# A change to a kernel

A Trainium2 kernel in raw Bass. Each change is traced through the code before it is run; then its result is given, and at the end why.

## The inputs

From the reference program:

~~~python
kernel_name = 'mk_macaron_d1_jaxref_r4_09c233'
~~~

The reference program's inputs, by name, type and shape:

~~~text
L0_attn_hidden: float32 [2, 4096, 256]
L0_attn_Wq: float32 [256, 256]
L0_attn_Wk: float32 [256, 256]
L0_attn_Wv: float32 [256, 256]
L0_attn_conv_q: float32 [256, 4]
L0_attn_conv_k: float32 [256, 4]
L0_attn_conv_v: float32 [256, 4]
L0_attn_Wb: float32 [16, 256]
L0_attn_Wa: float32 [16, 256]
L0_attn_A_log: float32 [16]
L0_attn_dt_bias: float32 [16]
L0_attn_Wg: float32 [256, 256]
L0_attn_norm_w: float32 [16]
L0_attn_Wo: float32 [256, 256]
L0_ffn_W_r: float32 [256, 256]
L0_ffn_W_k: float32 [256, 256]
L0_ffn_W_v: float32 [256, 256]
L0_ffn_mu_r: float32 [256]
L0_ffn_mu_k: float32 [256]
~~~

## The kernel

This version passes the check below. Parts that the changes do not touch are left out, as marked.

~~~python
from contextlib import ExitStack
import numpy as np
import concourse.bass as bass
from concourse import mybir
F32 = mybir.dt.float32
ACT = mybir.ActivationFunctionType
ALU = mybir.AluOpType
AX_X = mybir.AxisListType.X
B, SEQ, H, NH = 2, 4096, 256, 16
D = H // NH
C = 16
KC = 4
P = 128
TG = 128
GROUPS = SEQ // TG
M = H // P
HB = B * TG
# ... lines 18 to 30 stand in the diff
            return ctx.enter_context(nc.sbuf_tensor(name, shape, dt))
        def sem(name):
# ... lines 33 to 38 left out
        headp = sb("headp", [P, 4 + 2 * BH])
# ... lines 40 to 49 stand in the diff
        XN = [sb(f"XN{i}", [P, B * H]) for i in range(2)]
        XT = [sb(f"XT{i}", [P, M * B, 1 + TG]) for i in range(2)]
        YT = sb("YT", [P, M, B, CT + TG])
        XK = [sb(f"XK{i}", [P, COLS]) for i in range(2)]
        XR = [sb(f"XR{i}", [P, COLS]) for i in range(2)]
        KA, R = XK, XR
        CV = [sb(f"CV{i}", [P, COLS]) for i in range(3)]
# ... lines 57 to 91 stand in the diff
        rstd = sb("rstd", [P, 3, B])
# ... lines 93 to 99 left out
        GB = sb("GB", [P, COLS])
# ... lines 101 to 106 stand in the diff
        names = ("weights_in x_in out_stored zeroed setup_act setup_vec "
                 "stats1 rstd1 xn1 xt1_ps xt1 xk1 xr1 k1_ps r1_ps relu1 th1 ka1 v1_ps x1 "
# ... lines 109 to 117 stand in the diff
        def vw(ap, *dims):
# ... lines 119 to 136 stand in the diff
            def __init__(self, eng, semaphore):
                self.eng, self.sem, self.k = eng, semaphore, 0
            def done(self, ins):
                ins.then_inc(self.sem, 1)
                self.k += 1
            def settle(self):
                self.eng.wait_ge(self.sem, self.k)
        def on(segment, g, *args):
            if 0 <= g < GROUPS:
                segment(g, *args)
        block = ctx.enter_context(nc.Block())
        @block.sync
        def _(sp_):
            n_in = 0
            for n, ap in wts.items():
                sp_.dma_start(w[n][:], ap.rearrange("(k p) d -> p k d", p=P)).then_inc(s["weights_in"], 16)
# ... lines 153 to 213 stand in the diff
            def turn(src, signal):
                for k in range(M):
                    for b in range(B):
                        last = nc.tensor.transpose(ps[:, (k * B + b) * P:(k * B + b + 1) * P],
                                                   src[:, b * H + k * P:b * H + (k + 1) * P], ident)
                last.then_inc(signal, 1)
# ... lines 220 to 225 left out
            def rows_out(dst, wt, src, signal):
# ... lines 227 to 231 left out
                last.then_inc(signal, 1)
            def conv_cols(banks, wt, signal=None):
                for m in range(M):
                    o = banks[m] * BANK
                    for k in range(M):
                        last = mm(ps[:, o:o + B * (CT + TG)], wt[:, k, m * P:(m + 1) * P],
# ... lines 238 to 250 stand in the diff
                if g:
# ... lines 252 to 257 left out
            def ffn1_out(g):
# ... lines 259 to 264 stand in the diff
                if g >= 3:
                    pe.wait_ge(s["xt3"], g - 2)
                turn(XN[0], s["yt_ps"])
            def q_proj(g):
                pe.wait_ge(s["yt"], g + 1)
# ... lines 270 to 278 left out
            def k_proj(g):
# ... lines 280 to 283 left out
            def v_proj(g):
# ... lines 285 to 293 left out
            def square_sums(g):
                pe.wait_ge(s["cv"], g + 1)
                pe.wait_ge(s["sq_k"], g + 1)
                mm(bank(2), same_head, SQ[1][:], start=True, stop=True).then_inc(s["ssk_ps"], 1)
                pe.wait_ge(s["sq_q"], g + 1)
                mm(bank(1), same_head, SQ[0][:], start=True, stop=True).then_inc(s["ssq_ps"], 1)
# ... lines 300 to 318 stand in the diff
                pe.wait_ge(s["lb"], g + 1)
# ... lines 320 to 415 stand in the diff
                pe.wait_ge(s["x2"], g + 1)
                turn(XN[1], s["xt3_ps"])
            def ffn3_in(g):
                pe.wait_ge(s["xk3"], g + 1)
                pe.wait_ge(s["relu1"], min(g + 4, GROUPS))
                pe.wait_ge(s["rnq"], min(g + 3, GROUPS))
# ... lines 422 to 426 left out
            def ffn3_out(g):
# ... lines 428 to 433 left out
            for step in range(0, GROUPS + 3):
# ... lines 435 to 454 left out
                on(chain, c, 5)
# ... lines 456 to 484 stand in the diff
                af(rstd[:, u], lnv[:, u], ACT.Exp, scale=-0.5).then_inc(signal, 1)
# ... lines 486 to 507 left out
            def xt3(g):
# ... lines 509 to 514 left out
            def yt(g):
# ... lines 516 to 572 left out
            def beta_log(g):
                act.wait_ge(s["sz"], g + 1)
                if g:
                    act.wait_ge(s["tp"], g)
                af(packs(LB[:]), along(cz[:, BH:2 * BH]), ACT.Copy, scale=-1.0).then_inc(s["lb"], 1)
# ... lines 578 to 584 stand in the diff
                if g:
                    act.wait_ge(s["gram_used"], 4 * g)
                af(E[:], bank(4), ACT.Exp).then_inc(s["e"], 1)
            def exp_a(g):
                act.wait_ge(s["ea_ps"], g + 1)
                if g:
# ... lines 591 to 612 stand in the diff
            af(neg_a[:], a_log, ACT.Exp).then_inc(s["setup_act"], 1)
# ... lines 614 to 647 stand in the diff
            def stat1(g):
                pool.wait_ge(s["gb"], g + 1)
                if g:
                    pool.wait_ge(s["be"], g)
                tt(packs(ST[:]), packs(GB[:]), vw(after_j, [0, BH], [1, C]), ALU.mult).then_inc(s["stat1"], 1)
# ... lines 653 to 659 stand in the diff
            def square3(g):
                pool.wait_ge(s["relu3"], g + 1)
# ... lines 662 to 672 stand in the diff
                pool.wait_ge(s["gi"], g + 1)
# ... lines 674 to 688 stand in the diff
                on(g_diag, b)
# ... lines 690 to 697 left out
        def _(ve):
            tt, ts, stt = nc.vector.tensor_tensor, nc.vector.tensor_scalar, nc.vector.scalar_tensor_tensor
            own = Steps(ve, s["vec_step"])
            def chained(ins):
                own.done(ins)
                own.settle()
# ... lines 704 to 731 left out
            def norm3(g):
# ... lines 733 to 736 left out
            def mix(f, k_sig, r_sig):
# ... lines 738 to 740 left out
                for kind, dst, signal in ((1, XK, k_sig), (0, XR, r_sig)):
                    d3 = dst[f][:].rearrange("p (a t) -> p a t", t=TG)
                    for m in range(M):
                        rows = slice(m * B, (m + 1) * B)
# ... lines 745 to 768 left out
            def x2(g):
# ... lines 770 to 774 left out
            def x3(g):
# ... lines 776 to 780 left out
            def conv(i, banks, signal):
                d4 = CV[i][:].rearrange("p (m b t) -> p m b t", m=M, b=B)
                for tap in range(KC):
                    for m in range(M):
                        src = ps[:, banks[m] * BANK:banks[m] * BANK + B * (CT + TG)]
                        src = src.rearrange("p (b t) -> p b t", b=B)[:, :, tap:tap + TG]
# ... lines 787 to 804 left out
            def conv_k(g):
# ... lines 806 to 809 left out
            def conv_v(g):
                ve.wait_ge(s["v_ps"], g + 1)
                if g:
                    ve.wait_ge(s["vt"], g)
# ... lines 814 to 837 stand in the diff
            def soft2(g):
                ve.wait_ge(s["ez"], g + 1)
                ts(uz[:], ez[:], 1.0, None, ALU.add).then_inc(s["uz"], 1)
# ... lines 841 to 849 left out
                stt(cz[:], Z[:], 0.0, cz[:], ALU.max, ALU.add).then_inc(s["sz"], 1)
# ... lines 851 to 853 left out
                    ve.wait_ge(s["stat1"], g)
# ... lines 855 to 957 stand in the diff
            own.done(nc.vector.memset(YT[:, :, :, 0:CT], 0.0))
            own.done(nc.vector.memset(SA[0][:], 0.0))
            own.settle()
            ve.wait_ge(s["setup_act"], 1)
            chained(ts(neg_a[:], neg_a[:], -1.0, None, ALU.mult))
            nc.vector.memset(prod[:], 0.0).then_inc(s["zeroed"], 1)
            ve.wait_ge(s["weights_in"], 16 * N_IN)
            ve.wait_ge(s["zeroed"], N_ZERO)
            for step in range(-1, GROUPS + 3):
# ... lines 967 to 973 stand in the diff
                on(chain, c, 1)
# ... lines 975 to 983 left out
                on(chain, c, 3)
# ... lines 985 to 992 stand in the diff
                on(solve, b, 9, C - 1)
# ... lines 994 to 1015 stand in the diff
def kernel(**inputs):
# ... lines 1017 to 1021 left out
    cols = np.arange(COLS)[None, :]
# ... lines 1023 to 1029 left out
    conv_v = a["L0_attn_conv_v"][by_half]
    arrays["convw"] = np.ascontiguousarray(np.stack(
        [halves(v) for v in (a["L0_attn_conv_q"], a["L0_attn_conv_k"], conv_v)], 1))
    arrays["headp"] = np.ascontiguousarray(np.concatenate([
# ... lines 1034 to 1043 stand in the diff
    out = nc.dram_tensor("out_x", (B, SEQ, H), F32, kind="ExternalOutput").ap()
    macaron_kernel(nc, ap["x"], {n: ap[f"wT_{n}"] for n in WEIGHTS}, ap["mu"], ap["convw"], ap["wT_ab"],
                   ap["headp"], ap["consts"], ap["blocks"], out)
    r = _run(nc, [{f"in_{n}": v for n, v in arrays.items()}], core_ids=[0])
    return r.results[0]["out_x"]
~~~

## The check

Each version is built for the chip and then run in the instruction-level simulator with its race detector on. The run must end, and the outputs must be finite and agree with the reference within bounds. A version can fail by a data race, a semaphore race, a deadlock, NaN or inf, wrong values, a read of memory that it has not written, or a refusal by the build. The simulator fills memory that was never written with NaN and refuses most reads of bytes that still belong to an earlier tile. The race detector takes semaphore waits and drains, with what follows from them, as order. Queue order serves between TensorE's matmuls and transposes, except in the row-tile case below; on another engine it does not order a compute instruction's write after an earlier compute instruction's read, whatever the distance. It also counts as data races, when nothing orders them, two engines on one PSUM bank and 32-partition quadrant, reads included; two matmuls from different row tiles of one tiling mode into one bank and quadrant; and two Pool instructions in which different Q7 cores both read or both write the same 16 partitions, the cores being counted from each operand's start partition. A wait on an engine's compute instruction covers its earlier compute instructions. Most reads of SBUF or PSUM bytes last written under another tensor's name are refused, padding included.

## Change 1, to the kernel above

~~~diff
--- before.py
+++ after.py
@@ -18,13 +18,13 @@
 COLS = M * HB
 PACKS = COLS // C
 NCH = TG // C
-BN = B * NCH
 HP = P // C
 BANK = 512
 CT = KC - 1
-NX, NGS = 5, 4
+NX, NGS, NVT = 6, 4, 3
 RING = 8
-GRAM_BANKS = (5, 6, 4, 5)
+RING_BANKS = (5, 6, 4, 5)
+W = 2 * C
 def macaron_kernel(nc, x, wts, ffn_mu, convw, wab, hp, consts, blocks, out):
     with ExitStack() as ctx:
         def sb(name, shape, dt=F32):
@@ -40,10 +40,12 @@
         normw, eps5, eps6, eps6q = (headp[:, i:i + 1] for i in range(4))
         a_log, dt_b = headp[:, 4:4 + BH], headp[:, 4 + BH:4 + 2 * BH]
         neg_a = sb("neg_a", [P, BH])
-        cst = sb("cst", [P, 4, P])
-        ident, same_head, cum_i, by_i = (cst[:, i, :] for i in range(4))
+        cst = sb("cst", [P, 3, P])
+        ident, same_head, cum_i = (cst[:, i, :] for i in range(3))
         msk = sb("msk", [P, 3, C])
         after_j, upto_i, diag = msk[:, 0, :], msk[:, 1, :], msk[:, 2, :]
+        pair = sb("pair", [P, W + 2])
+        diag2, slot = pair[:, 0:W], pair[:, W:W + 2]
         t_one = sb("t_one", [P, COLS])
         X = [sb(f"X{i}", [P, B, H]) for i in range(NX)]
         GS = [sb(f"GS{i}", [P, COLS]) for i in range(NGS)]
@@ -57,35 +59,26 @@
         SQ = [sb(f"SQ{i}", [P, COLS]) for i in range(2)]
         RN = SQ
         KQI = sb("KQI", [P, 3, COLS])
-        VT = sb("VT", [P, COLS])
+        VT = [sb(f"VT{i}", [P, COLS]) for i in range(NVT)]
         E = sb("E", [P, COLS])
         EA = sb("EA", [P, COLS])
         EQ = sb("EQ", [P, COLS])
         GD = sb("GD", [P, COLS])
         BD = ST = GD
-        GI = sb("GI", [P, COLS])
+        GI2 = sb("GI2", [P, PACKS, W])
         QP = EQ
         AT = sb("AT", [P, COLS])
         A4 = sb("A4", [P, COLS])
-        T4 = sb("T4", [P, COLS])
-        TP = AT
+        TZ = sb("TZ", [P, 2, 2, C, C])
         prod = sb("prod", [P, 2 * 64])
-        KD = sb("KD", [P, COLS])
-        KP = sb("KP", [P, 2 * COLS])
-        WP = sb("WP", [P, 2 * COLS])
-        MT = sb("MT", [P, COLS])
+        K2, T2, KD2, V2, M2, S2 = (sb(n, [P, PACKS, 2, C]) for n in ("K2", "T2", "KD2", "V2", "M2", "S2"))
+        KP = sb("KP", [P, PACKS, W])
+        WP = [sb(f"WP{i}", [P, PACKS, 3 * C]) for i in range(2)]
         QE = [sb(f"QE{i}", [P, COLS]) for i in range(2)]
-        O2 = [sb(f"O2{i}", [P, COLS]) for i in range(2)]
-        BT = [sb(f"BT{i}", [P, COLS]) for i in range(2)]
         SA = [sb(f"SA{i}", [P, COLS]) for i in range(2)]
-        O = sb("O", [P, COLS])
         OSQ = sb("OSQ", [P, COLS])
-        RO, OT = OSQ, O
-        kt_sp = sb("kt_sp", [P, M, HP, HB])
-        d_sp = sb("d_sp", [P, M, HP, HB])
-        v_sp = sb("v_sp", [P, M, HP, HB])
-        m_sp = sb("m_sp", [P, M, HP, HB])
-        s_sp = sb("s_sp", [P, M, HP, HB])
+        RO = OSQ
+        OT = sb("OT", [P, COLS])
         st = sb("st", [P, 3, B, 6])
         mv = sb("mv", [P, 3, B, 2])
         lnv = sb("lnv", [P, 3, B])
@@ -101,6 +94,8 @@
         LB = A4
         be = sb("be", [P, PACKS])
         eg = sb("eg", [P, PACKS])
+        be2 = sb("be2", [P, PACKS, 2])
+        eg2 = sb("eg2", [P, PACKS, 2])
         ps = ctx.enter_context(nc.psum_tensor("ps", [P, 8 * BANK], F32))
         def bank(i):
             return ps[:, i * BANK:(i + 1) * BANK]
@@ -109,9 +104,8 @@
                  "stats2 rstd2 xn2 yt_ps yt q_ps k_ps v_ps g_ps cq ck cv z sz gb lb silu_q silu_k silu_v sq_q sq_k gs "
                  "ssq_ps ssk_ps rnq rnk khat qhat vt "
                  "nz ez uz lnu stat1 d_ps eq_ps e eq ea_ps ea em gd bd be eg qp gi t_one_in "
-                 "k_spread d_spread t_spread v_spread m_spread s_spread "
-                 "gram_ps gram_used at a4 tp t_ps wp kd_ps mt v2_ps bt o2 "
-                 "ch_ps ch_s o_ps o osq oss_ps ro ot wo_ps x2 "
+                 "k2 gram_ps gram_used a4 tp t_ps wp kd_ps mt b_ps v2 s2 "
+                 "ch_ps ch_s o_ps osq oss_ps ro ot wo_ps x2 "
                  "stats3 rstd3 xn3 xt3_ps xt3 xk3 xr3 k3_ps r3_ps relu3 th3 ka3 v3_ps x3 "
                  "act_step vec_step").split()
         s = {n: sem(n) for n in names}
@@ -119,18 +113,10 @@
             return bass.AP(tensor=ap.tensor, offset=ap.offset, ap=[list(ap.ap[0])] + [list(d) for d in dims])
         def packs(ap2):
             return ap2.rearrange("p (k c) -> p k c", c=C)
-        def turned(ap2):
-            return ap2.rearrange("p (m c k) -> p m c k", m=M, c=C)
-        def in_order(ap2):
-            return ap2.rearrange("p (m c k) -> p m k c", m=M, c=C)
-        def over_packs(ap2):
-            return vw(ap2, [0, M], [1, C], [0, BN])
         def along(ap2, n=C):
             return vw(ap2, list(ap2.ap[1]), [0, n])
-        def blk(spread, pk):
-            return spread[:, pk // BN].rearrange("p h (c k) -> p (h c) k", c=C)[:, :, pk % BN]
-        def one_pack(ap2, pk):
-            return ap2[:, (pk // BN) * HB:(pk // BN + 1) * HB].rearrange("p (c k) -> p c k", c=C)[:, :, pk % BN]
+        def over_packs(ap2):
+            return vw(ap2, [0, PACKS], list(ap2.ap[1]))
         x_v = x.rearrange("b (g p) c -> g p b c", p=P)
         o_v = out.rearrange("b (g p) c -> g p b c", p=P)
         class Steps:
@@ -153,61 +139,25 @@
                 n_in += 1
             for dst, src in ((w_ab[:], wab.rearrange("(k p) d -> p k d", p=P)), (mu[:], ffn_mu), (cw[:], convw),
                              (headp[:], hp),
-                             (cst[:], consts[:, 0:4 * P].rearrange("p (a b) -> p a b", a=4)),
-                             (msk[:], consts[:, 4 * P:4 * P + 3 * C].rearrange("p (a b) -> p a b", a=3)),
+                             (cst[:], consts[:, 0:3 * P].rearrange("p (a b) -> p a b", a=3)),
+                             (pair[:], consts[:, 3 * P + 3 * C:3 * P + 3 * C + W + 2]),
+                             (msk[:], consts[:, 3 * P:3 * P + 3 * C].rearrange("p (a b) -> p a b", a=3)),
                              (t_one[:], blocks[:, 0:COLS]), (KQI[:, 2, :], blocks[:, COLS:2 * COLS])):
                 sp_.dma_start(dst, src).then_inc(s["weights_in"], 16)
                 n_in += 1
             assert n_in == N_IN
-            def spread(dst, src, signal):
-                for h in range(HP):
-                    sp_.dma_start(dst[C * h:C * h + C, :, h, :],
-                                  src[C * h:C * h + C, :].rearrange("p (m k) -> p m k", m=M)).then_inc(signal, 16)
-            def spread_swapped(dst, src, signal):
-                for q in range(HP // 2):
-                    for i in range(2):
-                        for o in range(2):
-                            rows, to = 32 * q + C * i, 32 * q + C * o
-                            sp_.dma_start(dst[to:to + C, i, 2 * q + o, :],
-                                          src[rows:rows + C, o * HB:(o + 1) * HB]).then_inc(signal, 16)
-            def kd(g):
-                sp_.wait_ge(s["gram_used"], 4 * g + 4)
-                if g:
-                    sp_.wait_ge(s["kd_ps"], 2 * g)
-                spread(d_sp, KD[:], s["d_spread"])
-            def t(g):
-                sp_.wait_ge(s["tp"], g + 1)
-                sp_.wait_ge(s["gram_ps"], 4 * g + 4)
-                spread(kt_sp, TP[:], s["t_spread"])
-            def state(g):
-                sp_.wait_ge(s["ch_s"], g * NCH + NCH - 1)
-                if g:
-                    sp_.wait_ge(s["o_ps"], g)
-                spread_swapped(s_sp, SA[g % 2][:], s["s_spread"])
-            def m(g):
-                sp_.wait_ge(s["mt"], 2 * g + 2)
-                if g:
-                    sp_.wait_ge(s["ch_ps"], g * NCH)
-                spread_swapped(m_sp, MT[:], s["m_spread"])
-            def v(g):
-                sp_.wait_ge(s["vt"], g + 1)
-                if g:
-                    sp_.wait_ge(s["v2_ps"], 2 * g)
-                spread(v_sp, VT[:], s["v_spread"])
-            def k(g):
-                sp_.wait_ge(s["khat"], g + 1)
-                if g:
-                    sp_.wait_ge(s["t_ps"], 2 * g)
-                spread(kt_sp, KQI[:, 0, :], s["k_spread"])
-            sp_.wait_ge(s["zeroed"], N_ZERO)
-            for step in range(-1, GROUPS + 3):
-                a, b, c = step, step - 1, step - 2
-                on(kd, b)
-                on(t, b)
-                on(state, c)
-                on(m, b)
-                on(k, a)
-                on(v, a)
+            def load(g):
+                if g >= NX:
+                    sp_.wait_ge(s["out_stored"], (g - NX + 1) * 16)
+                sp_.dma_start(X[g % NX][:], x_v[g]).then_inc(s["x_in"], 16)
+            def store(g):
+                sp_.wait_ge(s["x3"], g + 1)
+                sp_.dma_start(o_v[g], X[g % NX][:]).then_inc(s["out_stored"], 16)
+            load(0)
+            for step in range(0, GROUPS + 3):
+                on(load, step + 1)
+                on(store, step - 3)
+            sp_.wait_ge(s["out_stored"], GROUPS * 16)
         @block.tensor
         def _(pe):
             mm = nc.tensor.matmul
@@ -238,13 +188,10 @@
                                   YT[:, k].rearrange("p b t -> p (b t)"), start=(k == 0), stop=(k == M - 1))
                 if signal is not None:
                     last.then_inc(signal, 1)
-            def decay_cols(at, u, b):
-                return vw(ps[:, at * BANK + u * HB + b * NCH:], [BN, C], [1, NCH])
             def turn1(g):
                 pe.wait_ge(s["xn1"], g + 1)
-                if g > 1:
-                    pe.wait_ge(s["bt"], 2 * (g - 1))
-                    pe.wait_ge(s["o2"], 2 * (g - 1))
+                if g:
+                    pe.wait_ge(s["ck"], g)
                 turn(XN[0], s["xt1_ps"])
             def ffn1_in(g):
                 pe.wait_ge(s["xk1"], g + 1)
@@ -259,6 +206,8 @@
                 pe.wait_ge(s["ka1"], g + 1)
                 if g:
                     pe.wait_ge(s["gs"], g)
+                if g >= 3:
+                    pe.wait_ge(s["ro"], g - 2)
                 rows_out(3, w["v_ffn"], KA[0], s["v1_ps"])
             def turn2(g):
                 pe.wait_ge(s["xn2"], g + 1)
@@ -300,19 +249,19 @@
             def decays(g):
                 pe.wait_ge(s["gb"], g + 1)
                 if g:
-                    pe.wait_ge(s["mt"], 2 * g)
-                    pe.wait_ge(s["bt"], 2 * g)
-                    pe.wait_ge(s["o2"], 2 * g)
+                    pe.wait_ge(s["mt"], 4 * g)
                 for u in range(M):
                     for b in range(B):
+                        o = 5 * BANK + (u * B + b) * P
                         c0 = b * NH * C + u * P
-                        last = mm(decay_cols(5, u, b), GB[:, c0:c0 + P], cum_i, start=True, stop=True)
+                        last = mm(ps[:, o:o + P], GB[:, c0:c0 + P], cum_i, start=True, stop=True)
                 last.then_inc(s["eq_ps"], 1)
                 pe.wait_ge(s["stat1"], g + 1)
                 for u in range(M):
                     for b in range(B):
+                        o = 4 * BANK + (u * B + b) * P
                         c0 = b * NH * C + u * P
-                        last = mm(decay_cols(4, u, b), ST[:, c0:c0 + P], cum_i, start=(u == 0 and b == 0), stop=False,
+                        last = mm(ps[:, o:o + P], ST[:, c0:c0 + P], cum_i, start=(u == 0 and b == 0), stop=False,
                                   skip_group_check=True)
                 last.then_inc(s["d_ps"], 1)
             def beta_in(g):
@@ -320,96 +269,95 @@
                 pe.wait_ge(s["e"], g + 1)
                 for u in range(M):
                     for b in range(B):
+                        o = 4 * BANK + (u * B + b) * P
                         c0 = b * NH * C + u * P
-                        last = mm(decay_cols(4, u, b), LB[:, c0:c0 + P], by_i, start=False,
+                        last = mm(ps[:, o:o + P], LB[:, c0:c0 + P], ident, start=False,
                                   stop=(u == M - 1 and b == B - 1), skip_group_check=True)
                 last.then_inc(s["ea_ps"], 1)
-            def kqi(pk):
-                return vw(KQI[:, 0, (pk // BN) * HB + pk % BN:], [COLS, 3], [BN, C])
+            def pairs(o, n, stat, pk, mov, **flags):
+                for q in range(P // W):
+                    rows = slice(q * W, (q + 1) * W)
+                    last = mm(ps[rows, o:o + n], stat[rows, pk].rearrange("p s c -> p (s c)"), mov[rows], **flags)
+                return last
             def gram(g, r):
                 if r == 0:
-                    pe.wait_ge(s["k_spread"], (g + 1) * 16 * HP)
+                    pe.wait_ge(s["k2"], 2 * g + 2)
                     pe.wait_ge(s["qhat"], g + 1)
                     pe.wait_ge(s["eq"], g + 1)
                 elif r == 1:
                     if g >= 2:
-                        pe.wait_ge(s["ro"], g - 1)
+                        pe.wait_ge(s["ot"], g - 1)
                 elif r == 2:
                     pe.wait_ge(s["ea"], g + 1)
                 else:
                     pe.wait_ge(s["gram_used"], 4 * g + 1)
-                o = GRAM_BANKS[r] * BANK
                 for i in range(RING):
                     pk = r * RING + i
-                    last = mm(ps[:, o + i * 3 * C:o + (i + 1) * 3 * C], blk(kt_sp, pk), kqi(pk),
-                              start=True, stop=True)
+                    last = pairs(RING_BANKS[r] * BANK + i * 3 * C, 3 * C, K2, pk, KQI[:, :, pk * C:(pk + 1) * C],
+                                 start=True, stop=True)
                 last.then_inc(s["gram_ps"], 1)
             def t_product(g, half):
                 if half == 0:
-                    pe.wait_ge(s["t_spread"], (g + 1) * 16 * HP)
+                    pe.wait_ge(s["tp"], g + 1)
                     pe.wait_ge(s["gram_used"], 4 * g + 2)
                 else:
                     pe.wait_ge(s["gram_used"], 4 * g + 3)
-                o = (6, 4)[half] * BANK
                 for i in range(C):
                     pk = half * C + i
-                    last = mm(ps[:, o + i * 2 * C:o + (i + 1) * 2 * C], blk(kt_sp, pk),
-                              KP[:, pk * 2 * C:(pk + 1) * 2 * C], start=True, stop=True)
+                    last = pairs((6, 4)[half] * BANK + i * W, W, T2, pk, KP[:, pk], start=True, stop=True)
                 last.then_inc(s["t_ps"], 1)
-            def d_product(g, half):
-                if half == 0:
-                    pe.wait_ge(s["d_spread"], (g + 1) * 16 * HP)
+            def d_product(g, r):
+                if r == 0:
                     pe.wait_ge(s["gram_used"], 4 * g + 4)
-                    pe.wait_ge(s["wp"], 2 * g + 1)
+                if r < 3:
+                    pe.wait_ge(s["wp"], 2 * g + (1 if r < 2 else 2))
                 else:
-                    pe.wait_ge(s["wp"], 2 * g + 2)
-                o = (5, 6)[half] * BANK
-                for i in range(C):
-                    pk = half * C + i
-                    last = mm(ps[:, o + i * 2 * C:o + (i + 1) * 2 * C], blk(d_sp, pk),
-                              WP[:, pk * 2 * C:(pk + 1) * 2 * C], start=True, stop=True)
+                    pe.wait_ge(s["mt"], 4 * g + 1)
+                for i in range(RING):
+                    pk = r * RING + i
+                    last = pairs(RING_BANKS[r] * BANK + i * 3 * C, 3 * C, KD2, pk, WP[g % 2][:, pk],
+                                 start=True, stop=True)
                 last.then_inc(s["kd_ps"], 1)
-            def v_product(g, b):
-                if b == 0:
-                    pe.wait_ge(s["v_spread"], (g + 1) * 16 * HP)
-                    pe.wait_ge(s["wp"], 2 * g + 2)
-                else:
-                    pe.wait_ge(s["yt"], g + 1)
-                    pe.wait_ge(s["ck"], min(g + 2, GROUPS))
-                    if g >= 2:
-                        pe.wait_ge(s["xt3"], g - 1)
-                o = (4, 0)[b] * BANK
-                for u in range(M):
-                    for n in range(NCH):
-                        pk = (u * B + b) * NCH + n
-                        last = mm(ps[:, o + (u * NCH + n) * 2 * C:o + (u * NCH + n + 1) * 2 * C], blk(v_sp, pk),
-                                  WP[:, pk * 2 * C:(pk + 1) * 2 * C], start=True, stop=True)
-                last.then_inc(s["v2_ps"], 1)
+            def b_product(g):
+                pe.wait_ge(s["vt"], g + 1)
+                pe.wait_ge(s["wp"], 2 * g + 2)
+                if g:
+                    pe.wait_ge(s["ch_s"], g * NCH)
+                w2 = WP[g % 2][:, :, 0:W].rearrange("p k (s c) -> p k s c", s=2)
+                for n in range(NCH):
+                    for ub in range(M * B):
+                        pk = ub * NCH + n
+                        last = pairs(7 * BANK + (n * M * B + ub) * D, D, w2, pk, VT[g % NVT][:, pk * C:(pk + 1) * C],
+                                     start=(n == 0 and ub == 0), stop=False, skip_group_check=True)
+                last.then_inc(s["b_ps"], 1)
             def chain(g, n):
                 if n == 0:
-                    pe.wait_ge(s["m_spread"], (g + 1) * 32 * HP)
+                    pe.wait_ge(s["mt"], 4 * g + 4)
                 pe.wait_ge(s["ch_s"], g * NCH + n)
-                for sb_ in range(M * B):
-                    i = sb_ * NCH + n
-                    last = mm(ps[:, 7 * BANK + (n * M * B + sb_) * D:7 * BANK + (n * M * B + sb_ + 1) * D],
-                              blk(m_sp, i), one_pack(SA[g % 2], i), start=True, stop=True)
+                for ub in range(M * B):
+                    pk = ub * NCH + n
+                    last = pairs(7 * BANK + (n * M * B + ub) * D, D, M2, pk, SA[g % 2][:, pk * D:(pk + 1) * D],
+                                 start=False, stop=True, skip_group_check=True)
                 last.then_inc(s["ch_ps"], 1)
             def o_product(g):
-                pe.wait_ge(s["s_spread"], (g + 1) * 32 * HP)
-                pe.wait_ge(s["mt"], min(2 * g + 4, 2 * GROUPS))
+                pe.wait_ge(s["s2"], 2 * g + 2)
+                pe.wait_ge(s["v2"], 2 * g + 2)
+                pe.wait_ge(s["mt"], min(4 * g + 8, 4 * GROUPS))
                 for pk in range(PACKS):
-                    last = mm(ps[:, 6 * BANK + pk * C:6 * BANK + (pk + 1) * C], blk(s_sp, pk),
-                              one_pack(QE[g % 2], pk), start=True, stop=True)
+                    o = 6 * BANK + pk * C
+                    pairs(o, C, S2, pk, QE[g % 2][:, pk * C:(pk + 1) * C], start=True, stop=False)
+                    last = pairs(o, C, V2, pk, WP[g % 2][:, pk, W:], start=False, stop=True)
                 last.then_inc(s["o_ps"], 1)
             def o_squares(g):
                 pe.wait_ge(s["osq"], g + 1)
-                pe.wait_ge(s["o"], g + 1)
-                mm(bank(6), same_head, OSQ[:], start=True, stop=True).then_inc(s["oss_ps"], 1)
+                pe.wait_ge(s["gs"], min(g + 3, GROUPS))
+                if g:
+                    pe.wait_ge(s["x3"], g)
+                mm(bank(3), same_head, OSQ[:], start=True, stop=True).then_inc(s["oss_ps"], 1)
             def wo(g):
                 pe.wait_ge(s["ot"], g + 1)
                 pe.wait_ge(s["xt1"], min(g + 4, GROUPS))
-                pe.wait_ge(s["bt"], min(2 * g + 4, 2 * GROUPS))
-                pe.wait_ge(s["o2"], min(2 * g + 4, 2 * GROUPS))
+                pe.wait_ge(s["ck"], min(g + 3, GROUPS))
                 rows_out(0, w["o"], OT, s["wo_ps"])
             def turn3(g):
                 pe.wait_ge(s["xn3"], g + 1)
@@ -456,29 +404,23 @@
                 on(ffn3_in, d)
                 on(q_proj, a)
                 on(chain, c, 6)
+                on(ffn3_out, d)
+                on(k_proj, a)
+                on(chain, c, 7)
                 on(t_product, b, 0)
                 on(t_product, b, 1)
-                on(chain, c, 7)
-                on(ffn3_out, d)
-                on(k_proj, a)
+                on(v_proj, a)
                 on(d_product, b, 0)
                 on(d_product, b, 1)
-                on(v_proj, a)
-                on(v_product, b, 0)
-                on(v_product, b, 1)
                 on(gate, a)
+                on(d_product, b, 2)
+                on(d_product, b, 3)
+                on(b_product, b)
                 on(square_sums, a)
         @block.scalar
         def _(act):
             af = nc.scalar.activation
             own = Steps(act, s["act_step"])
-            def load(g):
-                if g >= NX:
-                    act.wait_ge(s["out_stored"], (g - NX + 1) * 16)
-                act.dma_start(X[g % NX][:], x_v[g]).then_inc(s["x_in"], 16)
-            def store(g):
-                act.wait_ge(s["x3"], g + 1)
-                act.dma_start(o_v[g], X[g % NX][:]).then_inc(s["out_stored"], 16)
             def root(u, signal):
                 own.done(af(lnv[:, u], mv[:, u, :, 1], ACT.Ln, bias=eps5))
                 own.settle()
@@ -578,7 +520,7 @@
             def exp_q(g):
                 act.wait_ge(s["eq_ps"], g + 1)
                 if g:
-                    act.wait_ge(s["mt"], 2 * g)
+                    act.wait_ge(s["mt"], 4 * g)
                 af(EQ[:], bank(5), ACT.Exp).then_inc(s["eq"], 1)
             def exp_d(g):
                 act.wait_ge(s["d_ps"], g + 1)
@@ -591,22 +533,36 @@
                     act.wait_ge(s["gram_used"], 4 * g)
                     act.wait_ge(s["bd"], g)
                 af(EA[:], bank(4), ACT.Exp).then_inc(s["ea"], 1)
-            def o2(g, b):
-                act.wait_ge(s["v2_ps"], 2 * g + b + 1)
-                act.wait_ge(s["bt"], 2 * g + b + 1)
-                if g >= 2 and b == 0:
-                    act.wait_ge(s["o"], g - 1)
-                src = bank((4, 0)[b]).rearrange("p (u n k) -> p u n k", u=M, n=NCH)[:, :, :, C:2 * C]
-                dst = O2[g % 2][:].rearrange("p (u b n k) -> p u b n k", u=M, b=B, n=NCH)[:, :, b]
-                nc.scalar.copy(dst, src).then_inc(s["o2"], 1)
+            def in_slots(dst, src, signal):
+                for i in range(2):
+                    af(dst[:, :, i, :], packs(src), ACT.Copy, scale=slot[:, i:i + 1]).then_inc(signal, 1)
+            def k2(g):
+                act.wait_ge(s["khat"], g + 1)
+                if g:
+                    act.wait_ge(s["gram_ps"], 4 * g)
+                in_slots(K2, KQI[:, 0, :], s["k2"])
+            def v2(g):
+                act.wait_ge(s["vt"], g + 1)
+                if g:
+                    act.wait_ge(s["o_ps"], g)
+                in_slots(V2, VT[g % NVT][:], s["v2"])
+            def s2(g):
+                act.wait_ge(s["ch_s"], g * NCH + NCH - 1)
+                if g:
+                    act.wait_ge(s["o_ps"], g)
+                in_slots(S2, SA[g % 2][:], s["s2"])
+            def ln_exp_set():
+                nc.scalar.preload_act_table_set("natural_log_exp_and_others")
+            def silu_set():
+                nc.scalar.preload_act_table_set("silu_and_others")
             def o_square(g):
-                act.wait_ge(s["o"], g + 1)
+                act.wait_ge(s["o_ps"], g + 1)
                 if g:
                     act.wait_ge(s["ot"], g)
-                af(OSQ[:], O[:], ACT.Square).then_inc(s["osq"], 1)
+                af(OSQ[:], bank(6), ACT.Square).then_inc(s["osq"], 1)
             def o_root(g):
                 act.wait_ge(s["oss_ps"], g + 1)
-                own.done(af(RO[:], bank(6), ACT.Ln, bias=eps5, scale=1.0 / D))
+                own.done(af(RO[:], bank(3), ACT.Ln, bias=eps5, scale=1.0 / D))
                 own.settle()
                 af(RO[:], RO[:], ACT.Exp, scale=-0.5).then_inc(s["ro"], 1)
             act.wait_ge(s["weights_in"], 16 * N_IN)
@@ -614,34 +570,37 @@
             act.wait_ge(s["zeroed"], N_ZERO)
             for step in range(-1, GROUPS + 3):
                 a, b, c, d, p = step, step - 1, step - 2, step - 3, step + 1
+                ln_exp_set()
                 on(soft_exp, b)
                 on(soft_ln, b)
                 on(xt1, a)
                 on(beta_log, b)
+                on(o_square, d)
                 on(exp_q, b)
                 on(exp_d, b)
-                on(load, p)
-                on(o_square, d)
                 on(relu1, a)
                 on(o_root, d)
                 on(exp_a, b)
+                silu_set()
                 on(tanh1, a)
+                ln_exp_set()
                 on(rstd2, a)
                 on(rstd3, d)
                 on(xt3, d)
                 on(yt, a)
                 on(relu3, d)
+                silu_set()
                 on(tanh3, d)
                 on(silu_q, a)
-                on(store, d)
+                on(v2, c)
                 on(silu_k, a)
+                on(s2, c)
                 on(silu_v, a)
-                on(o2, b, 0)
-                on(o2, b, 1)
                 on(gate, a)
+                ln_exp_set()
                 on(norms, a)
+                on(k2, a)
                 on(rstd1, p)
-            act.wait_ge(s["out_stored"], GROUPS * 16)
         @block.gpsimd
         def _(pool):
             tt = nc.gpsimd.tensor_tensor
@@ -653,7 +612,7 @@
             def g_diag(g):
                 pool.wait_ge(s["eq"], g + 1)
                 pool.wait_ge(s["d_ps"], g + 1)
-                tt(turned(GD[:]), turned(EQ[:]), over_packs(diag), ALU.mult).then_inc(s["gd"], 1)
+                tt(packs(GD[:]), packs(EQ[:]), over_packs(diag), ALU.mult).then_inc(s["gd"], 1)
             def square1(g):
                 pool.wait_ge(s["relu1"], g + 1)
                 tt(KA[0][:], KA[0][:], KA[0][:], ALU.mult).then_inc(s["ka1"], 1)
@@ -662,11 +621,11 @@
                 tt(KA[1][:], KA[1][:], KA[1][:], ALU.mult).then_inc(s["ka3"], 1)
             def e_mask(g):
                 pool.wait_ge(s["e"], g + 1)
-                tt(turned(E[:]), turned(E[:]), over_packs(upto_i), ALU.mult).then_inc(s["em"], 1)
+                tt(packs(E[:]), packs(E[:]), over_packs(upto_i), ALU.mult).then_inc(s["em"], 1)
             def b_diag(g):
                 pool.wait_ge(s["ea"], g + 1)
                 pool.wait_ge(s["eg"], g + 1)
-                tt(turned(BD[:]), turned(EA[:]), over_packs(diag), ALU.mult).then_inc(s["bd"], 1)
+                tt(packs(BD[:]), packs(EA[:]), over_packs(diag), ALU.mult).then_inc(s["bd"], 1)
             def q_decayed(g):
                 pool.wait_ge(s["qhat"], g + 1)
                 pool.wait_ge(s["gd"], g + 1)
@@ -674,15 +633,15 @@
                 tt(QP[:], KQI[:, 1, :], EQ[:], ALU.mult).then_inc(s["qp"], 1)
             def g_ident(g):
                 if g:
-                    pool.wait_ge(s["mt"], 2 * g)
-                tt(turned(GI[:]), over_packs(diag), vw(EQ[:, (C - 1) * BN:], [HB, M], [0, C], [1, BN]), ALU.mult).then_inc(s["gi"], 1)
+                    pool.wait_ge(s["mt"], 4 * g)
+                tt(GI2[:], over_packs(diag2), vw(EQ[:, C - 1:], [C, PACKS], [0, W]), ALU.mult).then_inc(s["gi"], 1)
             def t_start(g):
                 if g:
                     pool.wait_ge(s["tp"], g)
-                nc.gpsimd.tensor_copy(T4[:], t_one[:]).then_inc(s["t_one_in"], 1)
-            for spread in (kt_sp, d_sp, v_sp, m_sp, s_sp):
-                nc.gpsimd.memset(spread[:], 0.0).then_inc(s["zeroed"], 1)
+                nc.gpsimd.tensor_copy(vw(TZ[:], [3 * C * C, 2], [1, C * C]), vw(t_one[:], [C * C, 2], [1, C * C])).then_inc(s["t_one_in"], 1)
+            nc.gpsimd.memset(TZ[:], 0.0).then_inc(s["zeroed"], 1)
             pool.wait_ge(s["weights_in"], 16 * N_IN)
+            pool.wait_ge(s["zeroed"], N_ZERO)
             for step in range(0, GROUPS + 3):
                 a, b, d = step, step - 1, step - 3
                 on(stat1, b)
@@ -814,24 +773,23 @@
                 conv(2, (1, 2), s["cv"])
             def v_turn(g):
                 ve.wait_ge(s["silu_v"], g + 1)
-                if g:
-                    ve.wait_ge(s["v_spread"], g * 16 * HP)
-                nc.vector.transpose(vw(VT[:], [1, BN], [HB, M], [BN, C]),
+                if g >= NVT:
+                    ve.wait_ge(s["v2"], 2 * (g - NVT + 1))
+                    ve.wait_ge(s["b_ps"], g - NVT + 1)
+                nc.vector.transpose(vw(VT[g % NVT][:], [C, B * NCH], [HB, M], [1, C]),
                                     vw(CV[2][:], [C, B * NCH], [HB, 2], [1, C])).then_inc(s["vt"], 1)
-            def by_pack(t):
-                return t[:].rearrange("p (m k c) -> p m k c", m=M, c=C)
             def k_normed(g):
                 ve.wait_ge(s["rnk"], g + 1)
                 if g:
-                    ve.wait_ge(s["k_spread"], g * 16 * HP)
+                    ve.wait_ge(s["k2"], 2 * g)
                     ve.wait_ge(s["gram_ps"], 4 * g)
-                tt(in_order(KQI[:, 0, :]), by_pack(CV[1]), by_pack(RN[1]), ALU.mult).then_inc(s["khat"], 1)
+                tt(KQI[:, 0, :], CV[1][:], RN[1][:], ALU.mult).then_inc(s["khat"], 1)
             def q_normed(g):
                 ve.wait_ge(s["rnq"], g + 1)
                 if g:
                     ve.wait_ge(s["qp"], g)
                     ve.wait_ge(s["gram_ps"], 4 * g)
-                tt(in_order(KQI[:, 1, :]), by_pack(CV[0]), by_pack(RN[0]), ALU.mult).then_inc(s["qhat"], 1)
+                tt(KQI[:, 1, :], CV[0][:], RN[0][:], ALU.mult).then_inc(s["qhat"], 1)
             def soft1(g):
                 ve.wait_ge(s["z"], g + 1)
                 stt(nz[:], Z[:], -1.0, Z[:], ALU.mult, ALU.min).then_inc(s["nz"], 1)
@@ -855,103 +813,93 @@
                 tt(packs(GB[:]), along(cz[:, 0:BH]), along(neg_a[:]), ALU.mult).then_inc(s["gb"], 1)
             def g_reduce(g):
                 ve.wait_ge(s["gd"], g + 1)
-                nc.vector.tensor_reduce(vw(eg[:], [BN, M], [1, BN]), in_order(GD[:]), AX_X, ALU.add).then_inc(s["eg"], 1)
+                nc.vector.tensor_reduce(eg[:], packs(GD[:]), AX_X, ALU.add).then_inc(s["eg"], 1)
+                ve.wait_ge(s["eg"], g + 1)
+                own.done(tt(eg2[:], along(eg[:], 2), over_packs(slot), ALU.mult))
             def b_reduce(g):
                 ve.wait_ge(s["bd"], g + 1)
-                nc.vector.tensor_reduce(vw(be[:], [BN, M], [1, BN]), in_order(BD[:]), AX_X, ALU.add).then_inc(s["be"], 1)
+                nc.vector.tensor_reduce(be[:], packs(BD[:]), AX_X, ALU.add).then_inc(s["be"], 1)
+                ve.wait_ge(s["be"], g + 1)
+                own.done(tt(be2[:], along(be[:], 2), over_packs(slot), ALU.mult))
             def gram(g, r):
                 if r == 0:
-                    ve.wait_ge(s["eg"], g + 1)
+                    own.settle()
                     ve.wait_ge(s["em"], g + 1)
                     ve.wait_ge(s["ea"], g + 1)
                     if g:
-                        ve.wait_ge(s["d_spread"], g * 16 * HP)
-                        ve.wait_ge(s["t_spread"], g * 16 * HP)
+                        ve.wait_ge(s["kd_ps"], 4 * g)
                         ve.wait_ge(s["t_ps"], 2 * g)
                 ve.wait_ge(s["gram_ps"], 4 * g + r + 1)
-                o = GRAM_BANKS[r] * BANK
-                u, b = divmod(r, B)
-                src = ps[:, o:o + RING * 3 * C].rearrange("p (k c) -> p c k", c=3 * C)
-                cols = u * HB + b * NCH
-                kp = KP[:, r * RING * 2 * C:(r + 1) * RING * 2 * C].rearrange("p (k c) -> p c k", c=2 * C)
-                e, ea, at, kd = (vw(t[:, cols:], [BN, C], [1, NCH]) for t in (E, EA, AT, KD))
-                e_last = vw(E[:, cols + (C - 1) * BN:], [0, C], [1, NCH])
-                e_pos = vw(eg[:, u * BN + b * NCH:], [0, C], [1, NCH])
-                own.done(tt(at, src[:, 0:C], ea, ALU.mult))
-                own.done(tt(kp[:, C:2 * C], src[:, C:2 * C], e, ALU.mult))
-                own.done(tt(kp[:, 0:C], src[:, 2 * C:3 * C], e_last, ALU.mult))
-                tt(kd, src[:, 2 * C:3 * C], e_pos, ALU.mult).then_inc(s["gram_used"], 1)
+                src = bank(RING_BANKS[r])[:, 0:RING * 3 * C].rearrange("p (k c) -> p k c", c=3 * C)
+                k_tok = src[:, :, 2 * C:3 * C]
+                rows = slice(r * RING, (r + 1) * RING)
+                own.done(tt(packs(AT[:])[:, rows], src[:, :, 0:C], packs(EA[:])[:, rows], ALU.mult))
+                own.done(tt(KP[:, rows, C:W], src[:, :, C:W], packs(E[:])[:, rows], ALU.mult))
+                own.done(tt(KP[:, rows, 0:C], k_tok, along(packs(E[:])[:, rows, C - 1]), ALU.mult))
+                tt(KD2[:, rows], vw(k_tok, [3 * C, RING], [0, 2], [1, C]), vw(eg2[:, rows], [2, RING], [1, 2], [0, C]),
+                   ALU.mult).then_inc(s["gram_used"], 1)
             def a_turn(g):
                 ve.wait_ge(s["gram_used"], 4 * g + 4)
                 nc.vector.transpose(vw(A4[:], [2 * C, C], [1, 2 * C]),
-                                    vw(AT[:], [BN, C], [HB, M], [1, BN])).then_inc(s["a4"], 1)
+                                    vw(AT[:], [1, C], [C, PACKS])).then_inc(s["a4"], 1)
             def solve(g, j0, j1):
                 if j0 == 0:
                     ve.wait_ge(s["a4"], g + 1)
                     ve.wait_ge(s["t_one_in"], g + 1)
+                tz = TZ[:].rearrange("p z s i j -> p (z s i j)")
                 for j in range(j0, j1):
                     ni, nj = C - 1 - j, j + 1
                     a_j = vw(A4[:, (j + 1) * 2 * C + j:], [C, 2], [2 * C, ni], [0, nj])
-                    t_j = vw(T4[:, j * C:], [C * C, 2], [0, ni], [1, nj])
-                    t_i = vw(T4[:, (j + 1) * C:], [C * C, 2], [C, ni], [1, nj])
+                    t_j = vw(tz[:, j * C:], [3 * C * C, 2], [0, ni], [1, nj])
+                    t_i = vw(tz[:, (j + 1) * C:], [3 * C * C, 2], [C, ni], [1, nj])
                     pr = vw(prod[:], [ni * nj, 2], [nj, ni], [1, nj])
                     chained(tt(pr, a_j, t_j, ALU.mult))
                     chained(tt(t_i, t_i, pr, ALU.subtract))
             def t_turn(g):
-                nc.vector.transpose(vw(TP[:], [BN, C], [HB, M], [1, BN]),
-                                    vw(T4[:], [1, C], [C, 2 * C])).then_inc(s["tp"], 1)
+                if g:
+                    ve.wait_ge(s["t_ps"], 2 * g)
+                nc.vector.transpose(vw(T2[:], [C, 2], [1, C], [W, PACKS]),
+                                    vw(TZ[:], [2 * C * C, 2], [1, C], [C, W])).then_inc(s["tp"], 1)
             def t_out(g, half):
                 ve.wait_ge(s["t_ps"], 2 * g + half + 1)
                 if half == 0:
-                    ve.wait_ge(s["be"], g + 1)
-                    if g:
-                        ve.wait_ge(s["v2_ps"], 2 * g)
-                        ve.wait_ge(s["kd_ps"], 2 * g)
-                n = COLS
+                    own.settle()
+                    if g >= 2:
+                        ve.wait_ge(s["o_ps"], g - 1)
+                        ve.wait_ge(s["b_ps"], g - 1)
                 rows = slice(half * C, (half + 1) * C)
-                tt(WP[:, half * n:(half + 1) * n].rearrange("p (k c) -> p k c", c=2 * C),
-                   bank((6, 4)[half]).rearrange("p (k c) -> p k c", c=2 * C), along(be[:, rows], 2 * C),
-                   ALU.mult).then_inc(s["wp"], 1)
-            def d_out(g, half):
-                ve.wait_ge(s["kd_ps"], 2 * g + half + 1)
-                if half == 0:
+                src = bank((6, 4)[half]).rearrange("p (k c) -> p k c", c=W)
+                own.done(tt(WP[g % 2][:, rows, 0:W].rearrange("p k (s c) -> p k s c", s=2),
+                            vw(src, [W, C], [0, 2], [1, C]), vw(be2[:, rows], [2, C], [1, 2], [0, C]), ALU.mult))
+                tt(WP[g % 2][:, rows, W:], src[:, :, C:W], along(be[:, rows]), ALU.mult).then_inc(s["wp"], 1)
+            def d_out(g, r):
+                ve.wait_ge(s["kd_ps"], 4 * g + r + 1)
+                if r == 0:
                     ve.wait_ge(s["gi"], g + 1)
                     ve.wait_ge(s["qp"], g + 1)
                     if g:
-                        ve.wait_ge(s["m_spread"], g * 32 * HP)
+                        ve.wait_ge(s["ch_ps"], g * NCH)
                     if g >= 2:
                         ve.wait_ge(s["o_ps"], g - 1)
-                src = bank((5, 6)[half]).rearrange("p (k c) -> p c k", c=2 * C)
-                qe, qp, mt, gi = (t[:, half * HB:(half + 1) * HB].rearrange("p (c k) -> p c k", c=C)
-                                  for t in (QE[g % 2], QP, MT, GI))
-                own.done(tt(qe, qp, src[:, C:2 * C], ALU.subtract))
-                tt(mt, gi, src[:, 0:C], ALU.subtract).then_inc(s["mt"], 1)
-            def b_turn(g, b):
-                ve.wait_ge(s["v2_ps"], 2 * g + b + 1)
-                if g >= 2 and b == 0:
-                    ve.wait_ge(s["ch_s"], (g - 1) * NCH)
-                nc.vector.transpose(vw(BT[g % 2][:, b * NCH:], [1, NCH], [HB, M], [BN, D]),
-                                    vw(bank((4, 0)[b]), [2 * C, NCH], [NCH * 2 * C, 2], [1, C])).then_inc(s["bt"], 1)
+                rows = slice(r * RING, (r + 1) * RING)
+                src = bank(RING_BANKS[r])[:, 0:RING * 3 * C].rearrange("p (k c) -> p k c", c=3 * C)
+                own.done(tt(packs(QE[g % 2][:])[:, rows], packs(QP[:])[:, rows], src[:, :, W:], ALU.subtract))
+                tt(M2[:, rows].rearrange("p k s c -> p k (s c)"), GI2[:, rows], src[:, :, 0:W],
+                   ALU.subtract).then_inc(s["mt"], 1)
             def chain(g, n):
                 ve.wait_ge(s["ch_ps"], g * NCH + n + 1)
-                if n == 0:
-                    ve.wait_ge(s["bt"], 2 * g + 2)
-                    if g:
-                        ve.wait_ge(s["s_spread"], g * 32 * HP)
+                if n == 0 and g:
+                    ve.wait_ge(s["s2"], 2 * g)
                 dst, m = (SA[g % 2], n + 1) if n < NCH - 1 else (SA[(g + 1) % 2], 0)
-                src = vw(ps[:, 7 * BANK + n * M * B * D:], [B * D, M], [D, B], [1, D])
-                tt(vw(dst[:, m:], [HB, M], [NCH, B], [BN, D]), src,
-                   vw(BT[g % 2][:, n:], [HB, M], [NCH, B], [BN, D]), ALU.add).then_inc(s["ch_s"], 1)
-            def o_add(g):
-                ve.wait_ge(s["o_ps"], g + 1)
-                ve.wait_ge(s["o2"], 2 * g + 2)
-                if g:
-                    ve.wait_ge(s["wo_ps"], g)
-                tt(O[:], bank(6), O2[g % 2][:], ALU.add).then_inc(s["o"], 1)
+                src = ps[:, 7 * BANK + n * M * B * D:7 * BANK + (n + 1) * M * B * D]
+                nc.vector.tensor_copy(vw(dst[:, m * D:], [TG, M * B], [1, D]),
+                                      vw(src, [D, M * B], [1, D])).then_inc(s["ch_s"], 1)
             def o_norm(g):
                 ve.wait_ge(s["ro"], g + 1)
                 ve.wait_ge(s["gs"], g + 1)
-                chained(stt(OT[:], O[:], normw, RO[:], ALU.mult, ALU.mult))
+                if g:
+                    ve.wait_ge(s["wo_ps"], g)
+                chained(stt(OT[:], bank(6), normw, RO[:], ALU.mult, ALU.mult))
                 tt(OT[:], OT[:], GS[g % NGS][:], ALU.mult).then_inc(s["ot"], 1)
             for i in range(2):
                 own.done(nc.vector.memset(XT[i][:, :, 0:1], 0.0))
@@ -967,7 +915,6 @@
                 a, b, c, d, p = step, step - 1, step - 2, step - 3, step + 1
                 on(soft1, b)
                 on(soft2, b)
-                on(o_add, d)
                 on(chain, c, 0)
                 on(mix1, a)
                 on(g_reduce, b)
@@ -985,8 +932,8 @@
                 on(x2, d)
                 on(solve, b, 0, 4)
                 on(chain, c, 4)
+                on(norm3, d)
                 on(norm2, a)
-                on(norm3, d)
                 on(solve, b, 4, 9)
                 on(mix3, d)
                 on(chain, c, 5)
@@ -994,22 +941,22 @@
                 on(t_turn, b)
                 on(conv_q, a)
                 on(chain, c, 6)
+                on(x3, d)
+                on(conv_k, a)
+                on(chain, c, 7)
                 on(t_out, b, 0)
                 on(t_out, b, 1)
-                on(chain, c, 7)
-                on(x3, d)
-                on(conv_k, a)
+                on(conv_v, a)
                 on(d_out, b, 0)
                 on(d_out, b, 1)
-                on(conv_v, a)
-                on(b_turn, b, 0)
-                on(b_turn, b, 1)
+                on(d_out, b, 2)
+                on(d_out, b, 3)
                 on(v_turn, a)
                 on(stats1, p)
                 on(k_normed, a)
                 on(q_normed, a)
                 on(norm1, p)
-N_IN, N_ZERO = 16, 6
+N_IN, N_ZERO = 17, 2
 AB0 = 320
 WEIGHTS = {"r_ffn": "L0_ffn_W_r", "k_ffn": "L0_ffn_W_k", "v_ffn": "L0_ffn_W_v", "q": "L0_attn_Wq", "k": "L0_attn_Wk",
            "v": "L0_attn_Wv", "g": "L0_attn_Wg", "o": "L0_attn_Wo"}
@@ -1034,10 +981,11 @@
         np.tile(a["L0_attn_norm_w"], HP)[:, None], np.full((P, 1), 1e-5), np.full((P, 1), 1e-6), np.full((P, 1), D * 1e-6),
         np.tile(a["L0_attn_A_log"], (P, B)), np.tile(a["L0_attn_dt_bias"], (P, B))], 1).astype(np.float32))
     arrays["consts"] = np.ascontiguousarray(np.concatenate([
-        np.eye(P), p // C == t // C, (p // C == t % NCH) & (p % C <= t // NCH), p == (t % NCH) * C + t // NCH,
-        p % C > c, c >= p % C, c == p % C], 1).astype(np.float32))
+        np.eye(P), p // C == t // C, (p // C == t // C) & (p % C <= t % C),
+        p % C > c, c >= p % C, c == p % C,
+        p % (2 * C) == np.arange(2 * C)[None, :], (p // C) % 2 == np.arange(2)[None, :]], 1).astype(np.float32))
     arrays["blocks"] = np.ascontiguousarray(np.concatenate([
-        np.broadcast_to((cols // C) % C == cols % C, (P, COLS)), (cols // BN) % C == p % C], 1).astype(np.float32))
+        np.broadcast_to((cols // C) % C == cols % C, (P, COLS)), cols % C == p % C], 1).astype(np.float32))
     nc = _bacc.Bacc("TRN2", target_bir_lowering=False, num_devices=1)
     ap = {n: nc.dram_tensor(f"in_{n}", v.shape, mybir.dt.from_np(v.dtype), kind="ExternalInput").ap()
           for n, v in arrays.items()}
~~~

### Trace

1. The hunks, in diff order.
 - Constants: `NX` 5→6, `NVT=3`, `RING_BANKS`, `W=32`.
 - Buffers: the five spread buffers go. `pair`, `GI2`, `TZ`, `K2`, `T2`, `KD2`, `V2`, `M2`, `S2`, two `WP`, three `VT`, `be2` and `eg2` arrive.
 - Names and helpers: semaphores `k2 b_ps v2 s2` are added; pack-major views replace the turned ones.
 - Sync: the spread DMAs go, and `load`/`store` move here (`x_in`, `out_stored`).
 - TensorE: `pairs` issues 32×32 tiles in banks 4, 5, 6, 7; `o_squares` moves to bank 3.
 - ScalarE: `in_slots` and the table-set calls arrive; `load`, `store` and `o2` go.
 - Pool: pack-major masks, `GI2`, `TZ`.
 - VectorE: slotted outputs, `chain` as a copy, `o_norm` reading bank 6.
 - Host: `consts`, `blocks`, `N_IN=17`, `N_ZERO=2`.

2. Constants and host. Eight weights plus nine list entries make 17. The `zeroed` increments are the `prod` and `TZ` memsets, so 2. `consts` is 3·128+48+34 wide; `pair` reads from 3P+3C and `msk` from 3P, as concatenated. `slot` is `(p // C) % 2`, matching the halves of a quadrant. SBUF loses five 16 KiB buffers and gains less. Closed.

3. Do `pairs` matmuls mix row tiles? For q=0..3, `stat[rows, pk]`, `mov[rows]` and `ps[rows, ...]` share partitions 32q..32q+31, so quadrant q is written only by row tile q. The Trainium skill's TensorE page allows tile starts 0/32/64/96. `K2[p, pk, s, c]` is zero unless s is p's half, hence the 32-row contraction keeps two heads apart. Closed.

4. Banks 4, 5, 6 for group g. `gram` writes 5, 6, 4, 5. Ring 1 waits `ot` g-1 for the bank-6 read by `o_norm`; ring 3 waits `gram_used` 4g+1. `t_product` uses 6 after 4g+2 and 4 after 4g+3. `d_product` uses 5 after 4g+4, 6 after `wp` 2g+1, 4 after 2g+2, and 5 after `mt` 4g+1. `decays` waits `mt` 4g. `o_product` waits `mt` up to 4g+8, covering the next group's read of bank 6. ScalarE and VectorE reads of bank 6 are ordered by osq → oss_ps → ro. Each reuse is held.

5. Bank 7. `b_product` clears bits once per quadrant (`start` only at n=0, ub=0); its 32 blocks of 16 columns fill 512. `chain` adds with `start=False`, same row tile and columns. `b_product(g)` waits `ch_s` 8g, after all reads of group g-1. PE `chain(g,n)` waits `ch_s` 8g+n, so each copy precedes the next write. Closed.

6. Bank 3. `o_squares(d)` waits `gs` d+3 and `x3` d; `ffn1_out(d+3)` waits `ro` d+1, which is `o_root(d)`. The order of these two calls on TensorE lies in left-out lines.

7. Algebra. `t_turn` reads `TZ` as (z, j, s·16+i) and writes `T2[(s i), pk, z, j]`, nonzero only for z=s because `TZ` off-diagonal blocks stay zero. `M2` has `KD2` on partitions and slotted `WP` on columns; contracting partitions with the state gives the state update. The older swapped state came from `b_turn`, which is gone, so `SA`, `M2` and `S2` keep one orientation. `VT` columns are pack-major, matching `pk * C`. Nothing wrong found.

8. Buffer reuse. `VT[g % 3]` waits `v2` and `b_ps` of g-3. `WP[g % 2]` waits `o_ps` and `b_ps` g-1. `M2` waits `ch_ps` 8g, `SA` waits `s2` 2g, `S2` and `V2` wait `o_ps` g. `be2` and `eg2` are settled before reading. `g_ident` reads `EQ` before `q_decayed` overwrites it, by `gi`. Closed.

9. Loads on Sync. The lines are `load(0)`, then per step `on(load, step + 1)` and `on(store, step - 3)`. `load` waits only `if g >= NX`, and `store(-3)` is filtered by `on`. So step 0 issues load 1, step 1 load 2, step 2 load 3, step 3 load 4, and only then `store(0)` waits `x3` 1. Five loads are therefore issued with no wait between them, all with `.then_inc(s["x_in"], 16)`. Can a wait for 16 be met by load 1 as well as load 0? The Trainium skill's DMA page says completion is not FIFO per issuing engine, and that two DMAs in flight on one semaphore can fill a count together before the first has landed. In the removed ScalarE code, `load(p)` stood behind `xt1(a)`, whose chain descends from the preceding group's data, which held it to one load at a time. Sync has no such predecessor. The `x_in` wait itself is in left-out VectorE lines, but nothing else would protect the first read of `X[0]`.

10. Stores. With printed lines only: step 3 issues `store(0)` after `x3` 1, step 4 issues `store(1)` after `x3` 2, and step 5's `load(6)` waits `out_stored` 16. Nothing waits on store 0 before store 1 is issued, so 32 increments can be outstanding against a wait for 16. A middle trip, step 20: `load(21)` waits 16·16 while stores 0..16, seventeen of them, are issued. In the former code `NX` was 5 and each step's load waited for every store issued so far, then issued the next one. The sixth slot and the move remove that alignment. The final wait for `GROUPS * 16` counts all stores and is sound.

11. Does another wait order these? `x3` shows that group's compute is done, not that an earlier store has landed. `store(1)` follows `store(0)` only by issue order on the Sync queue, which is not completion order. The question stays open into a fault: the wait in `load(6)` can be met by different increments.

12. Weighing. The compute rewrite holds where printed. The loads sharing `x_in` come first, in the opening instructions on every schedule; the `out_stored` wait follows at load 6. Both are waits that increments of more than one DMA can satisfy, so a semaphore race is forecast. The remaining chance lies in a detector that takes DMAs of one queue as completing in order.

Verdict before the run: it fails with a semaphore race (chance of passing: 23 in 100).

### Result

The version failed with a semaphore race.

~~~text
SemaphoreRace: DVE (I-37593) waits for semaphore $101 x_in >= 16, which can be met by SP (I-69) (incremented it to 16) and also by SP (I-73) (incremented it to 80): on hardware the wait may pass after either.
~~~

## Trying a fix

Step 9 found this: DVE's `x_in >= 16` races with SP's five unseparated loads, I-69 reaching 16 and I-73 reaching 80. Each load must wait for its predecessor's increments. Step 10's `out_stored` slip needs the same wait in `store`; the consumer waits then stay unchanged.

~~~diff
--- before.py
+++ after.py
@@ -150,7 +150,11 @@
                 if g >= NX:
                     sp_.wait_ge(s["out_stored"], (g - NX + 1) * 16)
+                if g:
+                    sp_.wait_ge(s["x_in"], g * 16)
                 sp_.dma_start(X[g % NX][:], x_v[g]).then_inc(s["x_in"], 16)
             def store(g):
                 sp_.wait_ge(s["x3"], g + 1)
+                if g:
+                    sp_.wait_ge(s["out_stored"], g * 16)
                 sp_.dma_start(o_v[g], X[g % NX][:]).then_inc(s["out_stored"], 16)
             load(0)
~~~

Before load g exactly g loads have been issued, so a count of 16g means all landed; stores follow the same arithmetic. Later increments are then ordered after the counted ones. Each new wait names only a DMA already issued, so it adds no deadlock cycle. The remaining risk is a second fault in the large compute rewrite, chiefly around bank 3 and the left-out lines. Chance of passing: 77 in 100.

The patched version passed the check.

The run confirms that the patched version passes the whole check in the simulator; it was not run on a chip. The patch is a cure: loads land one at a time, and so do stores. It gives up the overlap among successive loads and among successive stores. The two waits ran together, so neither is proven alone; the `out_stored` one answers a fault that no run showed. No further place shows in the printed code.

## Why change 1 failed

The deciding rule is on the Trainium skill's DMA page: completion is not FIFO per issuing engine, and two DMAs in flight on one semaphore can fill a count early. The page reports stale partitions seen that way on trn2 in one test program, so a chip could be harmed too.

Before the change `load(p)` stood on ScalarE behind `xt1(a)`, which likely descends from the data of load a, so one load was in flight. For stores, each load waited for all stores issued so far.

The trace in hindsight. The forecast was right, and step 9 decided it: five loads precede the first `x3` wait. Recounted and found right: `load(21)` waits for 16·16 with stores 0 to 16, seventeen, already issued; 32 blocks of 16 columns fill bank 7's 512.

Step 9 rested on the left-out `x_in` wait, which the message confirms. Step 6's call order rests on left-out lines; the patched version leaves those calls as they were and shows no race there in the simulator. Step 10's second fault was not reported by the failing run; the patched version guards it. Step 10 blames the sixth slot and the move for the lost alignment, but `on(load, ...)` comes before `on(store, ...)` within a step on both queues: with `NX` still 5 the load would wait for every store issued so far, so the sixth slot alone removes it.

To carry over. When DMA starts move to another queue, list what each start waited behind on the old one, and check each wait on a semaphore that the DMAs share: a DMA that the wait does not count must be ordered after that wait, or after the counted DMAs' full increments have arrived. A wait that counts every DMA issued on the semaphore, like the final one for `GROUPS * 16`, needs no order among them. Do the same when a slot is added, since it shifts the count that each start waits for.
